# A change to a kernel

A Trainium2 kernel in Tile for eight cores. Each change is traced through the code before it is run; then its result is given, and at the end why.

## The inputs

From the reference program:

~~~python
kernel_name = 'mk_seq_preln_d1_jaxref_r8_961147'
_drawn_inputs = setup_float32
def setup_float32(seed: int=0):
    np.random.seed(seed)
    _w = jnp.asarray
    def _L0_attn_setup():
        import jax, jax.numpy as jnp
        import numpy as np
        import math
        B, S, DM = (1, 256, 512)
        H, HKV, HD = (32, 8, 128)
        EPS = 1e-06
        NEG_INF = -1e+30
        def _alibi_slopes(n_heads: int) -> np.ndarray:
            start = 2 ** (-2 ** (-(math.log2(n_heads) - 3)))
            return np.array([start * start ** i for i in range(n_heads)], dtype=np.float32)
        def _rmsnorm(t, w):
            tf = t.astype(jnp.float32)
            inv = jax.lax.rsqrt(jnp.mean(tf * tf, axis=-1, keepdims=True) + EPS)
            return (tf * inv * w).astype(t.dtype)
        key = jax.random.key(0)
        ks = jax.random.split(key, 5)
        std = 0.02
        return {'x': jax.random.normal(ks[0], (B, S, DM), dtype=jnp.float32), 'Wq': jax.random.normal(ks[1], (H * HD, DM), dtype=jnp.float32) * std, 'Wk': jax.random.normal(ks[2], (HKV * HD, DM), dtype=jnp.float32) * std, 'Wv': jax.random.normal(ks[3], (HKV * HD, DM), dtype=jnp.float32) * std, 'Wo': jax.random.normal(ks[4], (H * HD, DM), dtype=jnp.float32).T * (std / math.sqrt(2 * 32)), 'q_norm_w': jnp.ones((HD,), dtype=jnp.float32), 'k_norm_w': jnp.ones((HD,), dtype=jnp.float32)}
    _L0_attn_in = _L0_attn_setup()
    def _L0_ffn_setup():
        import jax, jax.numpy as jnp
        import numpy as np
        ALPHA = 32
        R = 16
        SCALING = ALPHA / R
        key = jax.random.key(0)
        k1, k2, k3, k4 = jax.random.split(key, 4)
        B_, S, D = (4, 256, 512)
        H, r, O = (8, R, 512)
        x = jax.random.normal(k1, (B_, S, D), dtype=jnp.float32)
        A = jax.random.normal(k2, (H, r, D), dtype=jnp.float32) * 0.02
        Bm = jax.random.normal(k3, (H, O, r), dtype=jnp.float32) * 0.02
        Wr = jax.random.normal(k4, (H, D), dtype=jnp.float32) * 0.02
        br = jnp.zeros((H,), dtype=jnp.float32)
        return {'x': x, 'A': A, 'B': Bm, 'Wr': Wr, 'br': br}
    _L0_ffn_in = _L0_ffn_setup()
    _d = {'L0_attn_x': _L0_attn_in['x'], 'L0_attn_Wq': _L0_attn_in['Wq'], 'L0_attn_Wk': _L0_attn_in['Wk'], 'L0_attn_Wv': _L0_attn_in['Wv'], 'L0_attn_Wo': _L0_attn_in['Wo'], 'L0_attn_q_norm_w': _L0_attn_in['q_norm_w'], 'L0_attn_k_norm_w': _L0_attn_in['k_norm_w'], 'L0_ffn_A': _L0_ffn_in['A'], 'L0_ffn_B': _L0_ffn_in['B'], 'L0_ffn_Wr': _L0_ffn_in['Wr'], 'L0_ffn_br': _L0_ffn_in['br']}
    _x0 = _d['L0_attn_x']
    _d['L0_attn_x'] = jax.random.normal(jax.random.fold_in(jax.random.key(0), 1), (2, 1024, 512), dtype=_x0.dtype)
    del _x0
    return _d
def setup_float32(seed=0):
    import zlib
    import numpy as np
    out = dict(_drawn_inputs(seed))
    spreads = {'L0_attn_q_norm_w': (1.0, 0.6), 'L0_attn_k_norm_w': (1.0, 0.6), 'L0_ffn_br': (0.0, 0.1)}
    factors = {'L0_attn_Wq': 3.269, 'L0_attn_Wk': 3.268}
    for name, (base, spread) in spreads.items():
        noise = np.random.default_rng([zlib.crc32(name.encode()), seed]).standard_normal(out[name].shape)
        drawn = base * np.exp(spread * noise) if base else spread * noise
        out[name] = jnp.asarray(drawn.astype(out[name].dtype))
    for name, factor in factors.items():
        out[name] = (out[name] * factor).astype(out[name].dtype)
    return out
def setup_inputs():
    return {k: jnp.asarray(v).astype(jnp.bfloat16) for k, v in setup_float32(0).items()}
~~~

## The kernel

This version passes the check below.

~~~python
import math
import numpy as np
from concourse import mybir
import concourse.bass as bass
from concourse.kernels.custom_comms.mesh import (
    tile_mesh_allgather_device,
    tile_mesh_reducescatter_device,
)
A = mybir.AluOpType
ET = mybir.EngineType
F = mybir.ActivationFunctionType
AX = mybir.AxisListType
BF = mybir.dt.bfloat16
F32 = mybir.dt.float32
GROUPS = [list(range(8))]
ALL = ("core_a", "core_b", "hbm")
B, S, D, HD, NH = 2, 1024, 512, 128, 4
CSHIFT = 8.0
NBINS = 44
PIECES = [(0, 0, 8), (1, 5, 3), (1, 2, 3), (1, 0, 2)]
FFN = [[0], [1], [3, 2]]
ROW = {0: 0, 1: 0, 3: 0, 2: 16 * PIECES[3][2]}
ROWS = [sum(16 * PIECES[k][2] for k in ks) for ks in FFN]
OF = {k: g for g, ks in enumerate(FFN) for k in ks}
UNITS = [(0, [h]) for h in range(NH)]
UNITS += [(1, [0, 1]), (1, [2, 3]), (2, [0, 1]), (2, [2, 3]), (3, [0, 1, 2, 3])]
TH = 13
def input_shard_spec():
    return {
        "L0_attn_Wq": (ALL, None),
        "L0_attn_Wk": (ALL, None),
        "L0_attn_Wv": (ALL, None),
        "L0_attn_Wo": (None, ALL),
    }
def _slopes():
    start = 2 ** (-2 ** (-(math.log2(32) - 3)))
    return np.array([start * start**i for i in range(32)], dtype=np.float32)
def merge(*streams):
    items = []
    for k, (st, lo, hi) in enumerate(streams):
        for i, f in enumerate(st):
            items.append((lo + (hi - lo) * (i + 0.5) / len(st), k, i, f))
    for _, _, _, f in sorted(items, key=lambda t: t[:3]):
        f()
def kernel(tc, ins, outs):
    nc = tc.nc
    x, out = ins["L0_attn_x"], outs[0]
    V, SC, PE, GP = nc.vector, nc.scalar, nc.tensor, nc.gpsimd
    negsl = np.ascontiguousarray(
        np.broadcast_to(-_slopes().reshape(8, 1, NH), (8, 128, NH)).astype(np.float32)
    )
    sl_dram = nc.inline_tensor(negsl, name="neg_slopes")
    id_dram = nc.inline_tensor(np.eye(128, dtype=np.float32), name="ident_f32")
    with (
        tc.sbuf_pool(name="const", bufs=1) as cp,
        tc.sbuf_pool(name="big", bufs=1) as big,
        tc.psum_pool(name="ps", bufs=1) as pp,
        tc.sbuf_pool(name="wk", bufs=2) as wk,
        tc.sbuf_pool(name="fin", bufs=2) as fin,
    ):
        xT = big.tile([128, 4, 2048], BF, name="xT")
        wT = big.tile([128, 4, 768], BF, name="wT")
        wTc = big.tile([128, 4, 768], BF, name="wTc")
        woT = big.tile([128, NH, D], BF, name="woT")
        qkT = [big.tile([128, 5, S], BF, name=f"qkT{b}") for b in range(B)]
        vext = [big.tile([128, 8, 130], BF, name=f"vext{b}") for b in range(B)]
        aT = [big.tile([128, NH, S], BF, name=f"aT{b}") for b in range(B)]
        dec = [big.tile([128, S], BF, name=f"dec{h}") for h in range(NH)]
        def one(shape, dt, name):
            return pp.tile(shape, dt, name=name, tag="one", bufs=4)
        turn = [0]
        def two(name):
            turn[0] ^= 1
            return pp.tile([128, S], F32, name=name, tag=f"sp{turn[0]}")
        SC.preload_act_table_set("natural_log_exp_and_others")
        xf = x[:, :, :].rearrange("b s d -> (b s) d")
        def load_x(t):
            nc.sync.dma_start_transpose(
                out=xT[:, :, t * 256 : (t + 1) * 256], in_=xf[t * 256 : (t + 1) * 256, :]
            )
        nc.sync.dma_start_transpose(out=wT[:, :, 0:512], in_=ins["L0_attn_Wq"][:, :])
        load_x(0)
        nc.sync.dma_start_transpose(out=wT[:, :, 512:640], in_=ins["L0_attn_Wk"][:, :])
        nc.sync.dma_start_transpose(out=wT[:, :, 640:768], in_=ins["L0_attn_Wv"][:, :])
        for t in range(1, 8):
            load_x(t)
        delta = cp.tile([128, S], F32, name="delta")
        GP.iota(delta[:], pattern=[[1, S]], base=0, channel_multiplier=-1, allow_small_or_imprecise_dtypes=True)
        GP.tensor_scalar_max(out=delta[:, 0:128], in0=delta[:, 0:128], scalar1=0.0)
        pid = nc.gpsimd.partition_id()
        pid_sp = nc.sync.partition_id()
        nsl = cp.tile([128, NH], F32, name="nsl")
        GP.dma_start(out=nsl[:], in_=sl_dram[bass.ds(pid, 1), :, :].rearrange("o p h -> (o p) h"))
        ident_f = cp.tile([128, 128], F32, name="ident_f")
        nsl_e = cp.tile([128, NH], F32, name="nsl_e")
        V.tensor_scalar(out=nsl_e[:], in0=nsl[:], scalar1=128e-6 / math.sqrt(128.0), scalar2=None, op0=A.mult)
        SC.dma_start(out=ident_f[:], in_=id_dram[:, :])
        wqk = cp.tile([128, 2, 128], BF, name="wqk")
        SC.dma_start(out=wqk[:, 0, :], in_=ins["L0_attn_q_norm_w"][:].unsqueeze(0).to_broadcast([128, 128]))
        SC.dma_start(out=wqk[:, 1, :], in_=ins["L0_attn_k_norm_w"][:].unsqueeze(0).to_broadcast([128, 128]))
        ident = cp.tile([128, 128], BF, name="ident")
        V.tensor_copy(ident[:], ident_f[:])
        meanm = cp.tile([128, 128], BF, name="meanm")
        V.memset(meanm[:], 1.0 / 512)
        ones = cp.tile([128, 1], BF, name="ones")
        V.memset(ones[:], 1.0 / 512)
        wq_w = cp.tile([128, 128], BF, name="wq_w")
        V.tensor_tensor(out=wq_w[:], in0=wqk[:, 0, :], in1=wqk[:, 1, :], op=A.mult)
        for b in range(B):
            GP.memset(vext[b][:, :, 128:130], 1.0)
        eps5 = cp.tile([128, 1], F32, name="eps5")
        V.memset(eps5[:], 1e-5)
        cbias = cp.tile([128, 1], F32, name="cbias")
        V.memset(cbias[:], CSHIFT)
        def decay(h):
            SC.activation(dec[h][:], delta[:], F.Exp, bias=cbias[:], scale=nsl[:, h : h + 1])
            GP.affine_select(
                out=dec[h][:, 0:128], in_=dec[h][:, 0:128], pattern=[[1, 128]],
                compare_op=A.is_ge, fill=0.0, base=0, channel_multiplier=-1,
            )
        awT = cp.tile([128, 4, 136], BF, name="awT")
        bT = cp.tile([128, D], BF, name="bT")
        xoT = [cp.tile([128, 4, M], BF, name=f"xoT{g}") for g, M in enumerate(ROWS)]
        vare = cp.tile([128, 16], F32, name="vare")
        rstd = cp.tile([128, 16], F32, name="rstd")
        EXS = math.sqrt(128.0) / 128e-6
        NT = 64 + NBINS + 1
        chk = cp.tile([128, NT], F32, name="chk")
        rls, acc = chk[:, 0:64], chk[:, 64 : 64 + NBINS]
        V.memset(chk[:], 1.0)
        lim = cp.tile([128, NT], F32, name="lim")
        V.memset(lim[:, 0:64], math.exp(10.0 - CSHIFT))
        V.memset(lim[:, 64 : 64 + NBINS], math.exp(62.0 + CSHIFT))
        V.memset(lim[:, 64 + NBINS : NT], math.exp(13.0))
        ones_f = cp.tile([128, 128], F32, name="ones_f")
        V.memset(ones_f[:], 1.0)
        bin_no = [0]
        def center(lo, hi):
            mp = one([128, 512], F32, "mean_ps")
            for c in range(4):
                PE.matmul(mp[:, 0 : hi - lo], lhsT=meanm[:], rhs=wT[:, c, lo:hi], start=c == 0, stop=c == 3)
            mb = wk.tile([128, 512], BF, name="mb")
            SC.activation(mb[:, 0 : hi - lo], mp[:, 0 : hi - lo], F.Copy)
            for c in range(4):
                V.tensor_tensor(out=wTc[:, c, lo:hi], in0=wT[:, c, lo:hi], in1=mb[:, 0 : hi - lo], op=A.subtract)
        def warm(n):
            wp = one([128, 128], F32, "warm_ps")
            for _ in range(n):
                PE.matmul(wp[:], lhsT=meanm[:], rhs=meanm[:], start=True, stop=True)
        xsq = {}
        def squares(eng, lo, hi, cs=range(4)):
            if lo not in xsq:
                xsq[lo] = wk.tile([128, 4, (hi - lo) * 128], BF, name="xsq", bufs=3)
            c0, c1 = cs[0], cs[-1] + 1
            xg = xT[:, c0:c1, lo * 128 : hi * 128]
            if eng is SC:
                SC.activation(xsq[lo][:, c0:c1, :], xg, F.Square)
            else:
                eng.tensor_tensor(out=xsq[lo][:, c0:c1, :], in0=xg, in1=xg, op=A.mult)
        def stats_mm(lo, hi, st):
            n = hi - lo
            for t in range(n):
                tok = slice((lo + t) * 128, (lo + t + 1) * 128)
                for c in range(4):
                    PE.matmul(st[:, t : t + 1], lhsT=xT[:, c, tok], rhs=ones[:], start=c == 0, stop=c == 3)
                for c in range(4):
                    PE.matmul(
                        st[:, n + t : n + t + 1], lhsT=xsq[lo][:, c, t * 128 : (t + 1) * 128], rhs=ones[:], start=c == 0, stop=c == 3
                    )
        def stats_post(lo, hi, st):
            n = hi - lo
            m2 = wk.tile([128, 4], F32, name="m2")
            SC.activation(m2[:, 0:n], st[:, 0:n], F.Square)
            V.scalar_tensor_tensor(out=vare[:, lo:hi], in0=st[:, n : 2 * n], scalar=1e-5, in1=m2[:, 0:n], op0=A.add, op1=A.subtract)
        def stats_fin(lo, hi):
            n = hi - lo
            lnv = wk.tile([128, 4], F32, name="lnv")
            SC.activation(lnv[:, 0:n], vare[:, lo:hi], F.Ln)
            SC.activation(rstd[:, lo:hi], lnv[:, 0:n], F.Exp, scale=-0.5)
        def qkv_ps(T):
            if T % 2 == 0 and T < TH:
                ps = two("qkv_ps")
                return ps[:, 0:512], ps[:, 512:768], ps[:, 0:640], ps[:, 768:800]
            return one([128, 512], F32, "pq")[:], one([128, 256], F32, "pk")[:], None, None
        def qkv_mm(T, ps, lo, hi):
            for c in range(4):
                PE.matmul(ps, lhsT=xT[:, c, T * 128 : (T + 1) * 128], rhs=wTc[:, c, lo:hi], start=c == 0, stop=c == 3)
        def qkv(T):
            ps = qkv_ps(T)
            qkv_mm(T, ps[0], 0, 512)
            qkv_mm(T, ps[1], 512, 768)
            return ps
        tiles = {}
        us, sqs = {}, {}
        def qkv_evac(T):
            pq, pk, pqk, _ = tiles[T]
            u = us[T] = wk.tile([128, 640], BF, name="u", bufs=5)
            if pqk is not None:
                SC.activation(u[:], pqk, F.Copy)
            else:
                SC.activation(u[:, 0:512], pq, F.Copy)
                SC.activation(u[:, 512:640], pk[:, 0:128], F.Copy)
        def qkv_square(T):
            sq = sqs[T] = wk.tile([128, 5, 128], BF, name="sq", bufs=3)
            uh = us[T][:].rearrange("p (h d) -> p h d", h=5)
            GP.tensor_tensor(out=sq[:, 0:2], in0=uh[:, 0:2], in1=uh[:, 0:2], op=A.mult)
            V.tensor_tensor(out=sq[:, 2:5], in0=uh[:, 2:5], in1=uh[:, 2:5], op=A.mult)
        def qkv_v(T):
            SC.activation(vext[T // 8][:, T % 8, 0:128], tiles[T][1][:, 128:256], F.Copy, scale=rstd[:, T : T + 1])
        shs, sss, rr = {}, {}, {}
        def qkv_half(T):
            sh = shs[T] = wk.tile([128, 5, 64], BF, name="sh", bufs=3)
            V.tensor_tensor(out=sh[:], in0=sqs[T][:, :, 0:64], in1=sqs[T][:, :, 64:128], op=A.add)
        def qkv_sum(T):
            ss = sss[T] = wk.tile([128, 5], F32, name="ss", bufs=3)
            V.tensor_reduce(out=ss[:], in_=shs[T][:], axis=AX.X, op=A.add)
        def qkv_ln(T):
            r = rr[T] = wk.tile([128, 5], F32, name="r", bufs=3)
            SC.activation(r[:], sss[T][:], F.Ln, bias=vare[:, T : T + 1], scale=1.0 / 128e-6)
        def qkv_r(T):
            SC.activation(rr[T][:], rr[T][:], F.Exp, scale=-0.5)
        def qkv_norm(T):
            b, bt = T // 8, T % 8
            u, r = us[T], rr[T]
            qkn = u
            uq, uk = u[:, 0:512].rearrange("p (h d) -> p h d", h=4), u[:, 512:640]
            GP.tensor_tensor(out=uk, in0=uk, in1=r[:, 4:5].to_broadcast([128, 128]), op=A.mult)
            V.tensor_tensor(out=uq, in0=uq, in1=r[:, 0:4].unsqueeze(2).to_broadcast([128, 4, 128]), op=A.mult)
            GP.tensor_tensor(out=uk, in0=uk, in1=wq_w[:], op=A.mult)
            nc.sync.dma_start_transpose(out=qkT[b][:, :, bt * 128 : (bt + 1) * 128], in_=qkn[:])
        xo = [cp.tile([M, D], BF, name=f"xo{g}") for g, M in enumerate(ROWS)]
        a_nat = cp.tile([128, D], BF, name="a_nat")
        wr_nat = cp.tile([8, D], BF, name="wr_nat")
        b_nat = cp.tile([128, 4, 8, 16], BF, name="b_nat")
        br_t = cp.tile([128, 8], BF, name="br_t")
        def load_b(c):
            nc.sync.dma_start(
                out=b_nat[:, c],
                in_=ins["L0_ffn_B"][:, c * 128 : (c + 1) * 128, :].rearrange("h o r -> o h r"),
            )
        def load_xo(k):
            b, f0, nf = PIECES[k]
            src = x[b, f0 * 128 : (f0 + nf) * 128, :].rearrange("(f s p) d -> s p f d", s=8, p=16)
            nc.sync.dma_start(
                out=xo[OF[k]][ROW[k] : ROW[k] + 16 * nf, :], in_=src[bass.ds(pid_sp, 1), :, :, :].rearrange("o p f d -> (o p) f d")
            )
        loads = [
            *[lambda c=c: load_b(c) for c in range(4)],
            *[lambda k=k: load_xo(k) for k in range(len(PIECES))],
            lambda: nc.sync.dma_start(out=br_t[:], in_=ins["L0_ffn_br"][:].unsqueeze(0).to_broadcast([128, 8])),
            lambda: nc.sync.dma_start_transpose(out=woT[:], in_=ins["L0_attn_Wo"][:, :]),
            lambda: nc.sync.dma_start(out=wr_nat[:], in_=ins["L0_ffn_Wr"][:, :]),
            lambda: nc.sync.dma_start(out=a_nat[:], in_=ins["L0_ffn_A"][:, :, :].rearrange("h r d -> (h r) d")),
        ]
        def ffn_center():
            am = wk.tile([128, 2], F32, name="am", bufs=1)
            V.tensor_reduce(out=am[:, 0:1], in_=a_nat[:], axis=AX.X, op=A.add)
            V.tensor_reduce(out=am[0:8, 1:2], in_=wr_nat[:], axis=AX.X, op=A.add)
            V.tensor_scalar(out=am[:, 0:1], in0=am[:, 0:1], scalar1=1.0 / 512, scalar2=None, op0=A.mult)
            V.tensor_scalar(out=am[0:8, 1:2], in0=am[0:8, 1:2], scalar1=1.0 / 512, scalar2=None, op0=A.mult)
            V.tensor_scalar(out=a_nat[:], in0=a_nat[:], scalar1=am[:, 0:1], scalar2=None, op0=A.subtract)
            V.tensor_scalar(out=wr_nat[:], in0=wr_nat[:], scalar1=am[0:8, 1:2], scalar2=None, op0=A.subtract)
        def prep_a():
            tp = one([128, 4, 136], BF, "tp")
            for c in range(4):
                PE.transpose(tp[:, c, 0:128], a_nat[:, c * 128 : (c + 1) * 128], ident[:])
                PE.transpose(tp[:, c, 128:136], wr_nat[:, c * 128 : (c + 1) * 128], ident[0:8, 0:8])
            V.tensor_copy(awT[:], tp[:])
        def prep_b():
            tp = one([128, 512], BF, "tp")
            for c in range(4):
                PE.transpose(tp[:, c * 128 : (c + 1) * 128], b_nat[:, c].rearrange("p h r -> p (h r)"), ident[:])
            V.tensor_copy(bT[:], tp[:])
        def prep_x(k):
            M = ROWS[k]
            tp = one([128, 4, M], BF, "tp")
            for c in range(4):
                PE.transpose(tp[:, c, :], xo[k][:, c * 128 : (c + 1) * 128], ident[0:M, 0:M])
            V.tensor_copy(xoT[k][:], tp[:])
        def bins_of(units):
            bins = []
            for u in sorted(units, key=lambda u: (-u[2], u[0], u[1])):
                for bn in bins:
                    if sum(v[2] for v in bn) + u[2] <= S:
                        bn.append(u)
                        break
                else:
                    bins.append([u])
            return bins
        def att_scores(k, hs, P):
            b, f0, nf = PIECES[k]
            ilo, ihi = f0 * 128, (f0 + nf) * 128
            units = [(h, jb, ihi - max(ilo, 128 * jb)) for h in hs for jb in range(f0 + nf)]
            def do(gi, bn):
                sp = two("sp")
                off = 0
                pos = []
                for h, jb, n in bn:
                    pos.append(off)
                    done = 0
                    while done < n:
                        w = min(n - done, 512 - (off + done) % 512)
                        PE.matmul(
                            sp[:, off + done : off + done + w],
                            lhsT=qkT[b][:, 4, jb * 128 : (jb + 1) * 128],
                            rhs=qkT[b][:, h, ihi - n + done : ihi - n + done + w],
                            start=True, stop=True,
                        )
                        done += w
                    off += n
                e = wk.tile([128, S], BF, name="e", bufs=3)
                nb = bin_no[0]
                bin_no[0] += 1
                SC.activation(e[:, 0:off], sp[:, 0:off], F.Exp, scale=EXS, accum_out=acc[:, nb : nb + 1])
                pt = wk.tile([128, S], BF, name=f"pt{gi}")
                for (h, jb, n), o in zip(bn, pos):
                    x0 = ihi - n - 128 * jb
                    (GP if k == 0 and gi == 3 and hs != [0] else V).tensor_tensor(out=pt[:, o : o + n], in0=e[:, o : o + n], in1=dec[h][:, x0 : x0 + n], op=A.mult)
                    P[h, jb] = (pt, o, ihi - n)
            return [lambda gi=gi, bn=bn: do(gi, bn) for gi, bn in enumerate(bins_of(units))]
        def att_values(k, hs, P):
            b, f0, nf = PIECES[k]
            res = []
            on = {}
            def grp(h, u0):
                if u0 == f0:
                    on[h] = wk.tile([128, 8 if b == 0 else 3, 128], BF, name=f"on{b}", bufs=2 if b == 0 else 4)
                ibs = list(range(u0, min(u0 + 3, f0 + nf)))
                pv = one([128, 3, 129], F32, "pv")
                for u, ib in enumerate(ibs):
                    for jb in range(ib + 1):
                        pt, o, i0 = P[h, jb]
                        c0 = o + ib * 128 - i0
                        PE.matmul(pv[:, u, :], lhsT=pt[:, c0 : c0 + 128], rhs=vext[b][:, jb, 0:129], start=jb == 0, stop=jb == ib)
                n = len(ibs)
                rl = rls[:, (b * 4 + h) * 8 + u0 : (b * 4 + h) * 8 + u0 + n]
                V.reciprocal(rl, pv[:, 0:n, 128])
                V.tensor_tensor(
                    out=on[h][:, u0 - f0 : u0 - f0 + n, :], in0=pv[:, 0:n, 0:128],
                    in1=rl.unsqueeze(2).to_broadcast([128, n, 128]), op=A.mult,
                )
            def tr(h):
                if b == 0 and h < 3:
                    nc.sync.dma_start_transpose(
                        out=aT[b][:, h, :].rearrange("p (t q) -> p t q", t=8), in_=on[h][:].rearrange("p t d -> p (t d)")
                    )
                    return
                tp = one([128, S], BF, "tpa")
                for f in range(nf):
                    PE.transpose(tp[:, f * 128 : (f + 1) * 128], on[h][:, f, :], ident[:])
                dst = aT[b][:, h, f0 * 128 : (f0 + nf) * 128]
                if b == 0:
                    V.tensor_copy(dst, tp[:, 0 : nf * 128])
                else:
                    SC.activation(dst, tp[:, 0 : nf * 128], F.Copy)
            for i, h in enumerate(hs):
                for u0 in range(f0, f0 + nf, 3):
                    res.append(lambda h=h, u0=u0: grp(h, u0))
            return res, [lambda h=h: tr(h) for h in hs]
        parts, reds = {}, {}
        part3 = cp.tile([128, PIECES[3][2], D + 2], BF, name="part3")
        V.memset(part3[:, :, D : D + 2], 0.0)
        def proj(k):
            b, f0, nf = PIECES[k]
            def do(f):
                if f == 0:
                    parts[k] = part3 if k == 3 else fin.tile([128, nf, D], BF, name=f"part{min(k, 1)}", bufs=1 + min(k, 1))
                wp = one([128, D], F32, "wp")
                for h in range(NH):
                    PE.matmul(wp[:], lhsT=aT[b][:, h, (f0 + f) * 128 : (f0 + f + 1) * 128], rhs=woT[:, h, :], start=h == 0, stop=h == 3)
                if f % 2 == 0:
                    SC.activation(parts[k][:, f, 0:D], wp[:], F.Copy)
                else:
                    V.tensor_copy(parts[k][:, f, 0:D], wp[:])
            def rs():
                g = OF[k]
                w = D + 2 if g == 2 else D
                if g not in reds:
                    reds[g] = fin.tile([ROWS[g], w], BF, name=f"red{g}", bufs=1)
                dst = reds[g][ROW[k] : ROW[k] + 16 * nf, 0 : D + 2 if k == 3 else D]
                tile_mesh_reducescatter_device(
                    tc, dst, parts[k][:], "R (S p) f n -> S (p f) n", replica_groups=GROUPS, op=A.add
                )
            return [lambda f=f: do(f) for f in range(nf)] + [rs]
        st = {}
        def ffn_a(g):
            M = ROWS[g]
            red = reds[g]
            tp = one([128, 4, M], BF, "tpf")
            for c in range(4):
                PE.transpose(tp[:, c, :], red[:, c * 128 : (c + 1) * 128], ident[0:M, 0:M])
            rT = fin.tile([128, 4, M], BF, name="rT")
            SC.activation(rT[:], tp[:], F.Copy)
            x1 = fin.tile([M, D], F32, name="x1")
            V.tensor_tensor(out=x1[:], in0=red[:, 0:D], in1=xo[g][:], op=A.add)
            bs = fin.tile([M, 6], F32, name="bs")
            V.bn_stats(out=bs[:], in_=x1[:])
            mv = fin.tile([M, 2], F32, name="mv")
            V.bn_aggr(out=mv[:], in_=bs[:])
            rs = fin.tile([M, 1], F32, name="rs")
            SC.activation(rs[:], mv[:, 1:2], F.Ln, bias=eps5[0:M, :])
            SC.activation(rs[:], rs[:], F.Exp, scale=-0.5)
            st[g] = (rT, rs, x1)
        def ffn_b(g):
            M = ROWS[g]
            rT, rs, x1 = st[g]
            lp = one([128, 8 + M], F32, "lp")
            for n_, t_ in enumerate((xoT[g], rT)):
                for c in range(4):
                    PE.matmul(lp[0:M, 0:8], lhsT=t_[:, c, :], rhs=awT[:, c, 128:136], start=n_ + c == 0, stop=n_ == 1 and c == 3)
            for n_, t_ in enumerate((xoT[g], rT)):
                for c in range(4):
                    PE.matmul(lp[:, 8 : 8 + M], lhsT=awT[:, c, 0:128], rhs=t_[:, c, :], start=n_ + c == 0, stop=n_ == 1 and c == 3)
            low = fin.tile([128, M], F32, name="low")
            SC.activation(low[:], lp[:, 8 : 8 + M], F.Copy)
            lg = fin.tile([M, 8], F32, name="lg")
            V.scalar_tensor_tensor(out=lg[:], in0=lp[0:M, 0:8], scalar=rs[:], in1=br_t[0:M, :], op0=A.mult, op1=A.add)
            nm = fin.tile([M, 1], F32, name="nm")
            V.tensor_reduce(out=nm[:], in_=lg[:], axis=AX.X, op=A.max, negate=True)
            es = fin.tile([M, 8, 16], BF, name="es")
            sm = fin.tile([M, 1], F32, name="sme")
            SC.activation(es[:], lg[:].unsqueeze(2).to_broadcast([M, 8, 16]), F.Exp, bias=nm[:], accum_out=sm[:])
            rc = fin.tile([M, 1], F32, name="rc")
            V.reciprocal(rc[:], sm[:])
            V.tensor_scalar(out=rc[:], in0=rc[:], scalar1=rs[:], scalar2=256.0, op0=A.mult, op1=A.mult)
            st[g] = (low, es, rc, x1)
        def ffn_c(g):
            M = ROWS[g]
            low, es, rc, x1 = st[g]
            et = one([128, M], BF, "et")
            PE.transpose(et[:], es[:].rearrange("p h r -> p (h r)"), ident[0:M, 0:M])
            loT = fin.tile([128, M], BF, name="loT")
            V.tensor_tensor(out=loT[:], in0=low[:], in1=et[:], op=A.mult)
            st[g] = (loT, rc, x1)
        def ffn_d(g):
            M = ROWS[g]
            loT, rc, x1 = st[g]
            fp = one([M, D], F32, "fp")
            PE.matmul(fp[:], lhsT=loT[:], rhs=bT[:], start=True, stop=True)
            y = fin.tile([M, D], BF, name="y")
            V.scalar_tensor_tensor(out=y[:], in0=fp[:], scalar=rc[:], in1=x1[:], op0=A.mult, op1=A.add)
            ev = fin.tile([M, 8, D], BF, name="ev")
            tile_mesh_allgather_device(tc, ev[:], y[:], "R P F -> S P R F", replica_groups=GROUPS)
            for k in FFN[g]:
                b, f0, nf = PIECES[k]
                dst = out[b, f0 * 128 : (f0 + nf) * 128, :].rearrange("(f s p) d -> p f s d", s=8, p=16)
                (SC if k == 3 else nc.sync).dma_start(out=dst, in_=ev[ROW[k] : ROW[k] + 16 * nf])
        okp = []
        def guard_most():
            ok = wk.tile([128, NT + 64], F32, name="ok", bufs=1)
            V.tensor_tensor(out=ok[:, 0:NT], in0=chk[:], in1=lim[:], op=A.is_le)
            V.tensor_scalar(out=ok[:, NT:], in0=rls, scalar1=math.exp(-75.0), scalar2=None, op0=A.is_ge)
            for o in (0, NT):
                V.memset(last_piece(ok[:, o : o + 64]), 0.0)
            okc = wk.tile([128, 1], F32, name="okc")
            V.tensor_reduce(out=okc[:], in_=ok[:], axis=AX.X, op=A.add)
            okp.append(okc)
        def last_piece(t):
            return t.rearrange("p (b h u) -> p b h u", b=2, h=4)[:, 1, :, 0 : PIECES[3][2]]
        def guard_last():
            n = 4 * PIECES[3][2]
            ok = wk.tile([128, 2, 4, n // 4], F32, name="okl", bufs=1)
            V.tensor_scalar(out=ok[:, 0], in0=last_piece(rls), scalar1=math.exp(10.0 - CSHIFT), scalar2=None, op0=A.is_le)
            V.tensor_scalar(out=ok[:, 1], in0=last_piece(rls), scalar1=math.exp(-75.0), scalar2=None, op0=A.is_ge)
            okc = wk.tile([128, 1], F32, name="okc")
            V.tensor_reduce(out=okc[:], in_=ok[:].rearrange("p a h u -> p (a h u)"), axis=AX.X, op=A.add)
            okp.append(okc)
            cnt = one([128, 1], F32, "okp")
            for i, t in enumerate(okp):
                PE.matmul(cnt[:], lhsT=ones_f[:], rhs=t[:], start=i == 0, stop=i == 1)
            V.tensor_scalar(
                out=part3[:, 0, D : D + 2], in0=cnt[:].to_broadcast([128, 2]),
                scalar1=128.0 * (NT + 64) - 0.5, scalar2=None, op0=A.is_lt,
            )
        def read_guard():
            fi = fin.tile([1, 1], mybir.dt.int32, name="fi", bufs=1)
            V.tensor_scalar(out=fi[:], in0=reds[2][0:1, D : D + 1], scalar1=1.0, scalar2=None, op0=A.min)
            return fi
        def slow_tile(b, T, hs=range(NH)):
            n = (T + 1) * 128
            GP.iota(delta[:, 0:n], pattern=[[-1, n]], base=T * 128, channel_multiplier=1, allow_small_or_imprecise_dtypes=True)
            for h in hs:
                sp = two("sp")
                for lo in range(0, n, 512):
                    hi = min(lo + 512, n)
                    PE.matmul(sp[:, lo:hi], lhsT=qkT[b][:, h, T * 128 : n], rhs=qkT[b][:, 4, lo:hi], start=True, stop=True)
                z = wk.tile([128, S], F32, name="z", tag="xsq", bufs=3)
                V.scalar_tensor_tensor(out=z[:, 0:n], in0=delta[:, 0:n], scalar=nsl_e[:, h : h + 1], in1=sp[:, 0:n], op0=A.mult, op1=A.add)
                GP.affine_select(
                    out=z[:, n - 128 : n], in_=z[:, n - 128 : n], pattern=[[-1, 128]],
                    compare_op=A.is_ge, fill=-1e30, base=0, channel_multiplier=1,
                )
                nm = wk.tile([128, 1], F32, name="nmx")
                V.tensor_reduce(out=nm[:], in_=z[:, 0:n], axis=AX.X, op=A.max, negate=True)
                V.tensor_scalar(out=nm[:], in0=nm[:], scalar1=EXS, scalar2=None, op0=A.mult)
                p = wk.tile([128, S], BF, name="p", tag="e", bufs=3)
                SC.activation(p[:, 0:n], z[:, 0:n], F.Exp, bias=nm[:], scale=EXS)
                tp = one([128, S], BF, "tps")
                for j in range(T + 1):
                    PE.transpose(tp[:, j * 128 : (j + 1) * 128], p[:, j * 128 : (j + 1) * 128], ident[:])
                pT = wk.tile([128, S], BF, name="pT", tag="pt0", bufs=2)
                V.tensor_copy(pT[:, 0:n], tp[:, 0:n])
                pv = one([128, 129], F32, "pvs")
                for j in range(T + 1):
                    PE.matmul(pv[:], lhsT=pT[:, j * 128 : (j + 1) * 128], rhs=vext[b][:, j, 0:129], start=j == 0, stop=j == T)
                on = wk.tile([128, 128], BF, name="ons", tag="on1", bufs=4)
                rl = wk.tile([128, 1], F32, name="rlx")
                V.reciprocal(rl[:], pv[:, 128:129])
                V.tensor_scalar(out=on[:], in0=pv[:, 0:128], scalar1=rl[:], scalar2=None, op0=A.mult)
                tq = one([128, 128], BF, "tqs")
                PE.transpose(tq[:], on[:], ident[:])
                V.tensor_copy(aT[b][:, h, T * 128 : n], tq[:])
        def ffn(k):
            return [lambda f=f: f(k) for f in (ffn_a, ffn_b, ffn_c, ffn_d)]
        with tc.manual_schedule(engines={ET.PE, ET.Activation, ET.DVE, ET.Pool, ET.SP}):
            warm(34)
            center(0, 512)
            warm(8)
            tiles[0], tiles[1] = qkv_ps(0), qkv_ps(1)
            squares(V, 0, 2)
            decay(0)
            qkv_mm(0, tiles[0][0], 0, 512)
            decay(1)
            center(512, 768)
            decay(2)
            qkv_mm(1, tiles[1][0], 0, 512)
            stats_mm(0, 2, tiles[0][3])
            qkv_mm(0, tiles[0][1], 512, 768)
            stats_post(0, 2, tiles[0][3])
            stats_fin(0, 2)
            qkv_mm(1, tiles[1][1], 512, 768)
            squares(V, 2, 4)
            GROUP = {2: (2, 4), 4: (4, 8), 8: (8, 12), 12: (12, 16)}
            def step(T):
                if 2 <= T < 16:
                    tiles[T] = qkv_ps(T)
                    if T in GROUP:
                        stats_mm(*GROUP[T], tiles[T][3])
                    qkv_mm(T, tiles[T][0], 0, 512)
                    qkv_mm(T, tiles[T][1], 512, 768)
                if 2 <= T:
                    qkv_ln(T - 2)
                if T < 16:
                    qkv_evac(T)
                if 2 <= T:
                    qkv_r(T - 2)
                if 1 <= T <= TH:
                    qkv_v(T - 1)
                if TH <= T < 16:
                    qkv_v(T)
                if 1 <= T < 17:
                    qkv_half(T - 1)
                if T < 16:
                    qkv_square(T)
                if T in GROUP:
                    stats_post(*GROUP[T], tiles[T][3])
                    stats_fin(*GROUP[T])
                if 1 <= T < 17:
                    qkv_sum(T - 1)
                if 2 <= T:
                    qkv_norm(T - 2)
                if T == 1:
                    squares(V, 4, 8)
                if T in (5, 6, 7, 8):
                    squares(V, 12, 16, [T - 5])
                if T in (3, 4):
                    squares(V, 8, 12, range(T * 2 - 6, T * 2 - 4))
                if T == 7:
                    decay(3)
                if T == 2:
                    junk = wk.tile([128, 4, 128], BF, name="junk", tag="mb", bufs=2)
                    SC.activation(junk[:], wTc[:, :, 640:768], F.Square, accum_out=chk[:, 64 + NBINS : NT])
                if 6 <= T < 15:
                    loads[T - 6]()
            for T in range(TH):
                step(T)
            Ps = [{} for _ in UNITS]
            bins = att_scores(UNITS[0][0], UNITS[0][1], Ps[0])
            for T in range(TH, 16):
                step(T)
                if bins:
                    bins.pop(0)()
            for f in bins:
                f()
            step(16)
            step(17)
            for f in loads[9:]:
                f()
        with tc.manual_schedule(engines={ET.PE}):
            units = UNITS
            a0, b0, c0, d0 = ffn(0)
            a1, b1, c1, d1 = ffn(1)
            fills = {
                2: [([ffn_center], 0.25, 1)],
                3: [([prep_a, prep_b] + [lambda k=k: prep_x(k) for k in range(3)], 0.3, 1)],
                4: [(proj(0), 0.25, 0.75)],
                6: [(proj(1), 0.25, 0.9), ([a0], 0.15, 0.25), ([b0], 0.6, 0.7)],
                7: [([c0], 0, 0.1), ([d0], 0.4, 0.6)],
                8: [(proj(2), 0.25, 0.8), ([a1], 0.2, 0.3), ([b1], 0.7, 0.8), ([guard_most], 0.6, 0.7)],
            }
            left = []
            for n, (k, hs) in enumerate(units):
                vals, trs = att_values(k, hs, Ps[n])
                nxt = att_scores(units[n + 1][0], units[n + 1][1], Ps[n + 1]) if n + 1 < len(units) else []
                merge((vals, 0, 1), (nxt, 0, 1), (left, 0.12, 0.2), *fills.get(n, []))
                left = trs
            for f in left:
                f()
            p3 = proj(3)
            for f in [guard_last] + p3 + [c1, d1]:
                f()
            fa, fb, fc, fd = ffn(2)
            fa()
            fi = read_guard()
            for f in (fb, fc, fd):
                f()
            assert bin_no[0] <= NBINS
            unsafe = nc.values_load(fi[0:1, 0:1], min_val=0, max_val=1)
            with tc.If(unsafe != 0, preferred_fallthrough_block=False):
                for b in range(B):
                    for T in range(8):
                        slow_tile(b, T)
                V.memset(part3[:, :, D : D + 2], 0.0)
                reds.clear()
                for g, ks in enumerate(FFN):
                    for f in sum([proj(k) for k in ks], []) + ffn(g):
                        f()
~~~

## The check

Each version is built for the chip and then run in the instruction-level simulator with its race detector on. The run must end, and the outputs must be finite and agree with the reference within bounds. A version can fail by a data race, a semaphore race, a deadlock, NaN or inf, wrong values, a read of memory that it has not written, or a refusal by the build. The simulator fills memory that was never written with NaN and refuses most reads of bytes that still belong to an earlier tile. Tile gives a tile its slot at its first write; tiles of one tag take their slots in the order in which the code first writes them, while other ready work may be reordered; a deadlock over slots is found when the kernel is built.

## Change 1, to the kernel above

~~~diff
--- before.py
+++ after.py
@@ -24,7 +24,7 @@
 OF = {k: g for g, ks in enumerate(FFN) for k in ks}
 UNITS = [(0, [h]) for h in range(NH)]
 UNITS += [(1, [0, 1]), (1, [2, 3]), (2, [0, 1]), (2, [2, 3]), (3, [0, 1, 2, 3])]
-TH = 13
+TH = 11
 def input_shard_spec():
     return {
         "L0_attn_Wq": (ALL, None),
@@ -181,7 +181,8 @@
             if T % 2 == 0 and T < TH:
                 ps = two("qkv_ps")
                 return ps[:, 0:512], ps[:, 512:768], ps[:, 0:640], ps[:, 768:800]
-            return one([128, 512], F32, "pq")[:], one([128, 256], F32, "pk")[:], None, None
+            pq, pk = one([128, 512], F32, "pq"), one([128, 512], F32, "pk")
+            return pq[:], pk[:, 0:256], None, pk[:, 256:288]
         def qkv_mm(T, ps, lo, hi):
             for c in range(4):
                 PE.matmul(ps, lhsT=xT[:, c, T * 128 : (T + 1) * 128], rhs=wTc[:, c, lo:hi], start=c == 0, stop=c == 3)
~~~

### Trace

1. Hunks in order.
   - `TH = 13` becomes `TH = 11`. It touches `qkv_ps` (which T takes the two-bank tags sp0/sp1), both `qkv_v` ranges in `step`, and the loops `for T in range(TH)` and `for T in range(TH, 16)`.
   - In `qkv_ps`, the fallback branch makes `pk` a [128, 512] F32 tile of tag "one", with `pk[:, 0:256]` for k and v and `pk[:, 256:288]` for statistics in place of None.

2. PSUM space. A [128, 512] F32 tile takes 2048 bytes per partition, one bank. `pq` already had that size and PSUM slots are padded to a bank, so tag "one" stays at 4 banks. sp0 and sp1 hold 4096 bytes each, 4 banks together. The total is 8 of 8, unchanged.

3. Who takes which tag? With TH = 11, T = 0, 2, 4, 6, 8, 10 call `two`; odd T and 12, 14 call `one`. GROUP keys 2, 4 and 8 still get `ps[:, 768:800]`. Key 12 gets `pk[:, 256:288]`, so `tiles[12][3]` is not None. `stats_mm(12, 16, ...)` writes columns 0..7 of those 32, within bounds.

4. Do statistics and k/v sharing one bank lose a partial sum? In step 12 each `stats_mm` column group runs c = 0..3 to its end before the next start. `qkv_mm(T, tiles[T][1], 512, 768)` comes later; its start clears the bank's bits, not its data, as the Trainium skill's PSUM page states. The finished statistics survive, and no later matmul adds to them.

5. Slots of tag "one". T = 11 takes two, T = 12 two, and T = 13 reuses those of T = 11. Their readers are `qkv_evac(11)` and `qkv_v(11)`, both in step 11 because `if TH <= T < 16` holds. T = 14 reuses those of T = 12, whose last readers, `qkv_v` and `stats_post`, also belong to step 12. No circular wait appears.

6. Early scores. Bins of unit 0 hold 1024; 896+128; 768+256; 640+384; 512: five bins for T = 11..15. They read `qkT[0]`, whose last block is written by `qkv_norm(7)` in step 9. After T = 10, `turn` is 0, so bin 0 takes sp1, last held by T = 8 and read by `qkv_v(8)` in step 9. Bin 1 takes sp0 from T = 10, read by `qkv_v(10)` in step 11. `dec[0]` was made at the start. This move holds.

7. `qkv_v` coverage. `if 1 <= T <= TH: qkv_v(T - 1)` gives 0..10 in steps 1..11, and `if TH <= T < 16: qkv_v(T)` gives 11..15 in steps 11..15. Every tile occurs once.

8. Is `rstd` ready for each of these? `qkv_v(T)` has `scale=rstd[:, T : T + 1]`. Writers are `stats_fin(0, 2)` before the loop, then `stats_fin(*GROUP[T])` at T = 2 (columns 2, 3), 4 (4..7), 8 (8..11) and 12 (12..15).
   - Step 1: `qkv_v(0)` reads column 0, written.
   - Step 3: `qkv_v(2)` reads column 2, written in step 2.
   - Step 9: `qkv_v(8)` reads column 8, written in step 8.
   - Step 11: `qkv_v(10)`, then `qkv_v(11)`; columns 10 and 11 were written in step 8.
   - Step 12: `qkv_v(12)` reads column 12. Inside `step`, the two `qkv_v` lines stand before `if T in GROUP: stats_post(...); stats_fin(...)`. The writer of column 12 comes later in the same step.
   With TH = 13, tile 12 went through `qkv_v(T - 1)` in step 13, after that write.

9. Could anything else have filled column 12 or reorder the pair? `rstd` is made as `cp.tile([128, 16], F32, name="rstd")` with no memset, and `stats_fin` is its only writer. Activation is listed in `manual_schedule`, both instructions run there, and Tile orders the later write after the earlier read. So the scale operand is never-written SBUF.

10. Consequence. `vext[1][:, 4, 0:128]` would take NaN from the fill. Nothing rewrites it: the slow path recomputes attention from the same `vext`. Columns 13..15 are written in step 12 and read from step 13 on, so only tile 12 is hit.

11. `vare` for tile 12 is read by `qkv_ln(12)` in step 14, after `stats_post` in step 12, so the norms are unharmed.

12. Weighing. The bank sharing and slot turnover close. The certain fault is `qkv_v(12)` reading `rstd[:, 12:13]` before its first write, on every schedule. It should surface as a read of unwritten memory; the NaN passing into `vext[1]` is the same fault one step later.

Verdict before the run: it reads memory that it has not written, or goes out of bounds (chance of passing: 3 in 100).

### Result

The version read memory that it had not written, or went out of bounds.

~~~text
concourse.bass_interp.WorkerFailure: Worker process crashed during simulation: 1 (exit code 1), 2 (exit code 1), 3 (exit code 1), 4 (exit code 1), 5 (exit code 1), 6 (exit code 1), 7 (exit code 1), 8 (exit code 1)
Worker 1 raised RuntimeError: Attempt to read data for sbuf tensor rstd_171 (id: 37) accessed memory that's uninitialized
(The other workers' errors are in this exception's `raised`, and on stderr.)
~~~

## Trying a fix

Step 8 found this fault. The message's `rstd_171` is the tile `rstd`; `TH = 11` makes `qkv_v(12)` read `rstd[:, 12:13]` in step 12 ahead of `stats_fin(12, 16)`. Worker numbers 1 to 8 are the crashed workers, and each exit code is 1.

~~~diff
--- before.py
+++ after.py
@@ -548,6 +548,4 @@
                 if 1 <= T <= TH:
                     qkv_v(T - 1)
-                if TH <= T < 16:
-                    qkv_v(T)
                 if 1 <= T < 17:
                     qkv_half(T - 1)
@@ -557,4 +555,6 @@
                     stats_post(*GROUP[T], tiles[T][3])
                     stats_fin(*GROUP[T])
+                if TH <= T < 16:
+                    qkv_v(T)
                 if 1 <= T < 17:
                     qkv_sum(T - 1)
~~~

`stats_fin(12, 16)` now writes columns 12 to 15 before `qkv_v(12)` reads its scale, and tiles 11 to 15 are still each handled once. Every `pk` of T = 11 to 15 is still released within its own step, so four slots of tag "one" suffice. Vector work ahead of `stats_post` needs only `qkv_evac(12)`, which precedes it, so no wait cycle appears. The remaining risk is a fault in the earlier scores or the shared bank that the crash hid; both traced clean. Chance of passing: 92 in 100.

The patched version passed the check.

The pass confirms that the patch cures the fault, with `TH = 11` and the shared bank kept; it was not run on a chip. It gives up only the early place of `qkv_v(12)`, which now waits behind `stats_fin(12, 16)`; Activation's order is unchanged elsewhere. The forecast's "needs only `qkv_evac(12)`" is false: `qkv_half(11)` also reads `sqs[11]`, written in step 11 by Pool and Vector, which still closes no cycle.

## Why change 1 failed

The rule comes from the code and the check: the bytes of an activation's scale operand must be written, in program order, before they are read. Before the change, `TH = 13` protected these lines: it sent tile 12 through `qkv_v(T - 1)` in step 13, after `stats_fin(12, 16)` had run in step 12.

A chip would be harmed as well (not run): the scale would be whatever SBUF held, and nothing later rewrites that block of `vext[1]`.

The trace in hindsight. Step 8 decided it, and step 9 closed the other writers and the reordering. The recount agrees: 8 PSUM banks, five bins for T = 11 to 15, and `qkv_v` covering 0 to 10 and 11 to 15 once each.

Step 10's NaN in `vext[1]` was not reached, since the read itself was refused. The patched version bears out steps 2 to 6: it keeps `TH = 11`, the wider `pk` and the statistics beside k and v in one bank.

To carry over. When a threshold moves a consumer to an earlier step of a software pipeline, check for each index, above all the first of each group, that the call which writes its operand stands before it in program order, also where both belong to the same step.
